# A change to a kernel

A Trainium2 kernel in Tile for eight cores. Each change is traced through the code before it is run; then its result is given, and at the end why.

## The reference

~~~python
import numpy as np
import jax
import jax.numpy as jnp
def _softmax(x, axis=-1):
    return jax.nn.softmax(x, axis=axis)
def _gelu(x):
    return jax.nn.gelu(x, approximate=True)
def _silu(x):
    return jax.nn.silu(x)
def _sigmoid(x):
    return jax.nn.sigmoid(x)
def _layernorm(x, axis=-1, eps=1e-05):
    m = jnp.mean(x, axis=axis, keepdims=True)
    v = jnp.var(x, axis=axis, keepdims=True)
    return (x - m) / jnp.sqrt(v + eps)
def _scatter_add(tgt, idx, src, axis=0):
    return tgt.at[idx].add(src)
def _segment_sum(src, seg, n):
    return jax.ops.segment_sum(src, seg, n)
kernel_name = 'mk_seq_postln_d1_jaxref_r8_4d3ddc'
def setup_float32(seed: int=0):
    np.random.seed(seed)
    _w = jnp.asarray
    def _L0_attn_setup():
        import jax, jax.numpy as jnp
        import numpy as np
        B, S, D_IN, D_OUT, H = (2, 256, 128, 128, 16)
        HD = D_OUT // H
        key = jax.random.key(0)
        ks = jax.random.split(key, 6)
        x = jax.random.normal(ks[0], (B, S, D_IN), jnp.float32)
        Wq = jax.random.normal(ks[1], (D_IN, D_OUT), jnp.float32) * 0.02
        Wk = jax.random.normal(ks[2], (D_IN, D_OUT), jnp.float32) * 0.02
        Wv = jax.random.normal(ks[3], (D_IN, D_OUT), jnp.float32) * 0.02
        Wo = jax.random.normal(ks[4], (D_OUT, D_OUT), jnp.float32) * 0.02
        bo = jax.random.normal(ks[5], (D_OUT,), jnp.float32) * 0.02
        return {'x': x, 'Wq': Wq, 'Wk': Wk, 'Wv': Wv, 'Wo': Wo, 'bo': bo}
    _L0_attn_in = _L0_attn_setup()
    def _L0_ffn_setup():
        import jax, jax.numpy as jnp
        import numpy as np
        B, N, D, E, MULT = (4, 256, 128, 8, 4)
        F = D * MULT
        def _top2_gate(xn, Wg):
            logits = jnp.einsum('bnd,ed->bne', xn, Wg)
            probs = jax.nn.softmax(logits, axis=-1)
            top1 = jnp.argmax(probs, axis=-1)
            t1v = jnp.take_along_axis(probs, top1[..., None], axis=-1)[..., 0]
            masked = jnp.where(jax.nn.one_hot(top1, probs.shape[-1], dtype=bool), -jnp.inf, probs)
            top2 = jnp.argmax(masked, axis=-1)
            t2v = jnp.take_along_axis(masked, top2[..., None], axis=-1)[..., 0]
            denom = t1v + t2v + 1e-09
            combine = jnp.stack([t1v / denom, t2v / denom], axis=-1)
            idx = jnp.stack([top1, top2], axis=-1)
            return (combine, idx)
        key = jax.random.key(0)
        ks = jax.random.split(key, 8)
        s_in = 1.0 / np.sqrt(D)
        s_hid = 1.0 / np.sqrt(F)
        return {'x': jax.random.normal(ks[0], (B, N, D), dtype=jnp.float32), 'gamma': jnp.ones((D,), dtype=jnp.float32), 'beta': jnp.zeros((D,), dtype=jnp.float32), 'Wg': jax.random.normal(ks[1], (E, D), dtype=jnp.float32) * s_in, 'W1': jax.random.normal(ks[2], (E, D, F), dtype=jnp.float32) * s_in, 'b1': jax.random.normal(ks[3], (E, F), dtype=jnp.float32) * 0.01, 'W2': jax.random.normal(ks[4], (E, F, D), dtype=jnp.float32) * s_hid, 'b2': jax.random.normal(ks[5], (E, D), dtype=jnp.float32) * 0.01}
    _L0_ffn_in = _L0_ffn_setup()
    _d = {'L0_attn_x': _L0_attn_in['x'], 'L0_attn_Wq': _L0_attn_in['Wq'], 'L0_attn_Wk': _L0_attn_in['Wk'], 'L0_attn_Wv': _L0_attn_in['Wv'], 'L0_attn_Wo': _L0_attn_in['Wo'], 'L0_attn_bo': _L0_attn_in['bo'], 'L0_ffn_gamma': _L0_ffn_in['gamma'], 'L0_ffn_beta': _L0_ffn_in['beta'], 'L0_ffn_Wg': _L0_ffn_in['Wg'], 'L0_ffn_W1': _L0_ffn_in['W1'], 'L0_ffn_b1': _L0_ffn_in['b1'], 'L0_ffn_W2': _L0_ffn_in['W2'], 'L0_ffn_b2': _L0_ffn_in['b2']}
    _x0 = _d['L0_attn_x']
    _d['L0_attn_x'] = jax.random.normal(jax.random.fold_in(jax.random.key(0), 1), (16, 512, 128), dtype=_x0.dtype)
    del _x0
    return _d
def reference_float32(L0_attn_x, L0_attn_Wq, L0_attn_Wk, L0_attn_Wv, L0_attn_Wo, L0_attn_bo, L0_ffn_gamma, L0_ffn_beta, L0_ffn_Wg, L0_ffn_W1, L0_ffn_b1, L0_ffn_W2, L0_ffn_b2):
    def _L0_attn_ref(x, Wq, Wk, Wv, Wo, bo):
        import jax, jax.numpy as jnp
        import numpy as np
        B, S, D_IN, D_OUT, H = (2, 256, 128, 128, 16)
        HD = D_OUT // H
        b, s, _ = x.shape
        def to_heads(t):
            return t.reshape(b, s, H, HD).transpose(0, 2, 1, 3)
        Q = to_heads(x @ Wq)
        K = to_heads(x @ Wk)
        V = to_heads(x @ Wv)
        scale = 1.0 / jnp.sqrt(jnp.asarray(HD, x.dtype))
        scores = jnp.einsum('bhqd,bhkd->bhqk', Q, K) * scale
        causal_mask = jnp.triu(jnp.ones((s, s), dtype=bool), k=1)
        scores = jnp.where(causal_mask, jnp.asarray(-1000000.0, scores.dtype), scores)
        weights = jax.nn.softmax(scores, axis=-1)
        attn = jnp.einsum('bhqk,bhkd->bhqd', weights, V)
        attn = attn.reshape(b, s, D_OUT)
        return attn @ Wo + bo
    def _L0_ffn_ref(x, gamma, beta, Wg, W1, b1, W2, b2):
        import jax, jax.numpy as jnp
        import numpy as np
        B, N, D, E, MULT = (4, 256, 128, 8, 4)
        F = D * MULT
        def _top2_gate(xn, Wg):
            logits = jnp.einsum('bnd,ed->bne', xn, Wg)
            probs = jax.nn.softmax(logits, axis=-1)
            top1 = jnp.argmax(probs, axis=-1)
            t1v = jnp.take_along_axis(probs, top1[..., None], axis=-1)[..., 0]
            masked = jnp.where(jax.nn.one_hot(top1, probs.shape[-1], dtype=bool), -jnp.inf, probs)
            top2 = jnp.argmax(masked, axis=-1)
            t2v = jnp.take_along_axis(masked, top2[..., None], axis=-1)[..., 0]
            denom = t1v + t2v + 1e-09
            combine = jnp.stack([t1v / denom, t2v / denom], axis=-1)
            idx = jnp.stack([top1, top2], axis=-1)
            return (combine, idx)
        residual = x
        mu = jnp.mean(x, axis=-1, keepdims=True)
        var = jnp.mean(jnp.square(x - mu), axis=-1, keepdims=True)
        xn = (x - mu) / jnp.sqrt(var + 1e-05) * gamma + beta
        combine, idx = _top2_gate(xn, Wg)
        n_expert = Wg.shape[0]
        onehot = jax.nn.one_hot(idx, n_expert, dtype=x.dtype)
        gates = jnp.einsum('bns,bnse->ebn', combine, onehot)
        def body(acc, params):
            w1, b1e, w2, b2e, g = params
            h = jax.nn.gelu(jnp.einsum('bnd,df->bnf', xn, w1) + b1e, approximate=True)
            y = jnp.einsum('bnf,fd->bnd', h, w2) + b2e
            return (acc + g[..., None] * y, None)
        out, _ = jax.lax.scan(body, jnp.zeros_like(x), (W1, b1, W2, b2, gates))
        return residual + out
    x = L0_attn_x
    x = _layernorm(x + _L0_attn_ref(x, L0_attn_Wq, L0_attn_Wk, L0_attn_Wv, L0_attn_Wo, L0_attn_bo), axis=-1)
    x = _layernorm(x + _L0_ffn_ref(x, L0_ffn_gamma, L0_ffn_beta, L0_ffn_Wg, L0_ffn_W1, L0_ffn_b1, L0_ffn_W2, L0_ffn_b2), axis=-1)
    return x
_drawn_inputs = setup_float32
def setup_float32(seed=0):
    import zlib
    import numpy as np
    out = dict(_drawn_inputs(seed))
    spreads = {'L0_ffn_gamma': (1.0, 0.2), 'L0_ffn_beta': (0.0, 0.1)}
    factors = {'L0_attn_Wq': 8.0,
     'L0_attn_Wk': 8.0,
     'L0_attn_Wv': 4.989,
     'L0_attn_Wo': 4.59,
     'L0_ffn_b1': 22.705,
     'L0_ffn_b2': 8.0}
    for name, (base, spread) in spreads.items():
        noise = np.random.default_rng([zlib.crc32(name.encode()), seed]).standard_normal(out[name].shape)
        drawn = base * np.exp(spread * noise) if base else spread * noise
        out[name] = jnp.asarray(drawn.astype(out[name].dtype))
    for name, factor in factors.items():
        out[name] = (out[name] * factor).astype(out[name].dtype)
    return out
def setup_inputs():
    return {k: jnp.asarray(v).astype(jnp.bfloat16) for k, v in setup_float32(0).items()}
def reference(**inputs):
    out = reference_float32(**{k: v.astype(jnp.float32) for k, v in inputs.items()})
    return jax.tree.map(lambda v: v.astype(jnp.bfloat16), out)
~~~

## The kernel

This version passes the check below.

~~~python
from contextlib import ExitStack
import ml_dtypes
import numpy as np
import concourse.bass as bass
import concourse.tile as tile
from concourse import mybir
from concourse.libnrt import (
    PhysicalAddress,
    get_dma_mask_from_physical,
    logical_to_physical_core_id,
)
BF = mybir.dt.bfloat16
F32 = mybir.dt.float32
ALU = mybir.AluOpType
ACT = mybir.ActivationFunctionType
AX = mybir.AxisListType
ET = mybir.EngineType
_N_CORES = 8
EPS = 1e-5
NB, S, D = 2, 512, 128
H, HD = 16, 8
E, F = 8, 512
def input_shard_spec():
    return {"L0_attn_x": (("core_a", "core_b", "hbm"), None, None)}
def _const_tables():
    p = np.arange(128)
    ident = np.eye(128, dtype=np.float32)
    maskv = (p[:, None] // 32 == np.arange(32)[None, :] // 8).astype(np.float32)
    tri = (np.arange(32)[None, :] >= p[:, None] % 32).astype(np.float32)
    maskk = np.repeat(((p[:, None] % 32) // 8 == np.arange(4)[None, :]), 32, axis=1).astype(np.float32)
    hsel = (p[:, None] // 8 == np.arange(16)[None, :]).astype(np.float32)
    q = p[:, None, None] + 128 * np.arange(4)[None, :, None]
    causal = np.where(np.arange(512)[None, None, :] <= q, 0.0, -1e30).astype(np.float32).reshape(128, 2048)
    return np.concatenate([ident, maskk, maskv, tri, hsel], axis=1).astype(ml_dtypes.bfloat16), causal.astype(ml_dtypes.bfloat16)
UNITS = [[0]] + [[i, 16 - i] for i in range(1, 8)] + [[8]]
STEPS = [(kbs, pr) for kbs in UNITS for pr in range(2)]
SCALE = float(1.0 / np.sqrt(8.0))
SAFE = 75.0
def kernel(tc: tile.TileContext, ins: dict, outs: list) -> None:
    nc = tc.nc
    cbf_np, causal_np = _const_tables()
    cbf_d = nc.inline_tensor(cbf_np, name="cbf")
    causal_d = nc.inline_tensor(causal_np, name="causal")
    with ExitStack() as ctx:
        _body(tc, nc, ctx, ins, outs[0], cbf_d, causal_d)
def _body(tc, nc, ctx, ins, out, cbf_d, causal_d):
    x = ins["L0_attn_x"]
    V, P, A, T = nc.vector, nc.gpsimd, nc.scalar, nc.tensor
    const = ctx.enter_context(tc.sbuf_pool(name="const", bufs=1))
    work = ctx.enter_context(tc.sbuf_pool(name="work", bufs=2))
    ptp = ctx.enter_context(tc.sbuf_pool(name="ptp", bufs=9))
    hp = ctx.enter_context(tc.sbuf_pool(name="hp", bufs=5))
    drp = ctx.enter_context(tc.tile_pool(name="drp", bufs=2, space=bass.MemoryType.DRAM))
    ps_m = ctx.enter_context(tc.psum_pool(name="ps_m", bufs=2))
    actx = ctx.enter_context(ExitStack())
    ps_sc = actx.enter_context(tc.psum_pool(name="ps_sc", bufs=2, reuse_waits="tile"))
    ps_nd = actx.enter_context(tc.psum_pool(name="ps_nd", bufs=1, reuse_waits="tile"))
    ctx.enter_context(tc.manual_schedule())
    x_sb = [const.tile([128, 4, D], BF, name=f"x_sb{b}") for b in range(NB)]
    cbf = const.tile([128, 336], BF, name="cbf_sb")
    wq = const.tile([128, 128], BF, name="wq")
    wk = const.tile([128, 128], BF, name="wk")
    wv = const.tile([128, 128], BF, name="wv")
    wo = const.tile([128, 128], BF, name="wo")
    nc.sync.dma_start(out=x_sb[0][:], in_=x[0].rearrange("(p t) d -> p t d", t=4))
    A.dma_start(out=cbf[:], in_=cbf_d[:])
    nc.sync.dma_start(out=wk[:], in_=ins["L0_attn_Wk"][:])
    A.dma_start(out=wq[:], in_=ins["L0_attn_Wq"][:])
    nc.sync.dma_start(out=wv[:], in_=ins["L0_attn_Wv"][:])
    nc.sync.dma_start(out=x_sb[1][:], in_=x[1].rearrange("(p t) d -> p t d", t=4))
    nc.sync.dma_start(out=wo[:], in_=ins["L0_attn_Wo"][:])
    ident = cbf[:, 0:128]
    maskk = cbf[:, 128:256].rearrange("p (j c) -> p j c", j=4)
    maskv = cbf[:, 256:288]
    tri = cbf[:, 288:320]
    hsel = cbf[:, 320:336]
    dummy = const.tile([128, 512], BF, name="dummy")
    V.memset(dummy[:], 0.0)
    warm = const.tile([128, 1], F32, name="warm")
    V.memset(warm[:], 0.0)
    A.activation(warm[:], warm[:], ACT.Tanh)
    A.activation(warm[:], warm[:], ACT.Exp)
    hones = const.tile([16, 1], BF, name="hones")
    V.memset(hones[:], 1.0)
    nhalf = const.tile([128, 8], F32, name="nhalf")
    P.memset(nhalf[:], -0.5)
    bo_bc = const.tile([128, D], BF, name="bo_bc")
    P.dma_start(out=bo_bc[:], in_=ins["L0_attn_bo"][:].partition_broadcast(128))
    gam = const.tile([128, 1], BF, name="gam")
    bet = const.tile([128, 1], BF, name="bet")
    P.dma_start(out=gam[:], in_=ins["L0_ffn_gamma"][:].rearrange("(d o) -> d o", o=1))
    P.dma_start(out=bet[:], in_=ins["L0_ffn_beta"][:].rearrange("(d o) -> d o", o=1))
    wg = const.tile([8, 128], BF, name="wg")
    P.dma_start(out=wg[:], in_=ins["L0_ffn_Wg"][:])
    b1sb = const.tile([32, 128], BF, name="b1sb")
    P.dma_start(out=b1sb[:], in_=ins["L0_ffn_b1"].rearrange("e (c p) -> (e c) p", p=128))
    b2sb = const.tile([8, 128], BF, name="b2sb")
    P.dma_start(out=b2sb[:], in_=ins["L0_ffn_b2"][:])
    w1 = const.tile([128, E, F], BF, name="w1")
    w2 = const.tile([128, E, 4, D], BF, name="w2")
    for e in range(0, E, 2):
        nc.sync.dma_start(out=w1[:, e:e + 2, :], in_=ins["L0_ffn_W1"][e:e + 2].rearrange("e d f -> d e f"))
        nc.sync.dma_start(out=w2[:, e:e + 2], in_=ins["L0_ffn_W2"][e:e + 2].rearrange("e (c p) d -> p e c d", p=128))
    xb = [const.tile([128, 4, D], F32, name=f"xb{b}") for b in range(NB)]
    qt = [const.tile([128, S], BF, name=f"qt{b}") for b in range(NB)]
    xt = [const.tile([128, S], BF, name=f"xt{b}") for b in range(NB)]
    kbd = [const.tile([128, 16, 4, 32], BF, name=f"kbd{b}") for b in range(NB)]
    vbd = [const.tile([128, 16, 4, 32], BF, name=f"vbd{b}") for b in range(NB)]
    wgt = const.tile([128, 8], BF, name="wgt")
    b1t = const.tile([128, 32], F32, name="b1t")
    gt = [const.tile([128, 4, 8], F32, name=f"gt{b}") for b in range(NB)]
    x2 = [const.tile([128, 4, D], F32, name=f"x2{b}") for b in range(NB)]
    xnt = [const.tile([128, S], BF, name=f"xnt{b}") for b in range(NB)]
    acc = [const.tile([128, 4, D], F32, name=f"acc{b}") for b in range(NB)]
    attnT = [const.tile([128, 16, 32], BF, name=f"attnT{b}") for b in range(NB)]
    PIECES = [(0, 0, 4), (1, 0, 2), (1, 2, 4)]
    mine = [const.tile([128, hi - lo, D], BF, name=f"mine{k}") for k, (_, lo, hi) in enumerate(PIECES)]
    recv = [const.tile([128, _N_CORES, hi - lo, D], BF, name=f"recv{k}") for k, (_, lo, hi) in enumerate(PIECES)]
    def prep_small():
        t = ps_m.tile([128, 512], BF, name="misc")
        T.transpose(t[:, 0:8], wg[:], ident[0:8, 0:8])
        T.transpose(t[:, 8:40], b1sb[:], ident[0:32, 0:32])
        V.tensor_copy(out=wgt[:], in_=t[:, 0:8])
        V.tensor_copy(out=b1t[:], in_=t[:, 8:40])
    def prep_xt(b):
        t = ps_m.tile([128, 4, 128], BF, name="misc")
        for i in range(4):
            T.transpose(t[:, i], x_sb[b][:, i, :], ident)
        V.tensor_copy(out=xt[b][:].rearrange("d (p t) -> d t p", t=4), in_=t[:])
    kt = [const.tile([128, 16, 32], BF, name=f"kt{b}") for b in range(NB)]
    def evac(eng, o, i):
        if eng is A:
            A.copy(out=o, in_=i)
        else:
            eng.tensor_copy(out=o, in_=i)
    def prep_k(b, eng):
        t = ps_m.tile([128, 512], F32, name="misc")
        T.matmul(t[:], wk[:], xt[b][:], start=True, stop=True)
        evac(eng, kt[b][:].rearrange("p k c -> p (k c)"), t[:])
    def prep_kbd(b, k4, eng):
        eng.tensor_tensor(out=kbd[b][:, k4 * 4:k4 * 4 + 4], in0=kt[b][:, k4 * 4:k4 * 4 + 4].unsqueeze(2).to_broadcast([128, 4, 4, 32]),
                          in1=maskk.unsqueeze(1).to_broadcast([128, 4, 4, 32]), op=ALU.mult)
    def prep_q(b, eng):
        t = ps_m.tile([128, 512], F32, name="misc")
        T.matmul(t[:], wq[:], xt[b][:], start=True, stop=True)
        evac(eng, qt[b][:], t[:])
    def prep_v(b, k4):
        t = ps_m.tile([128, 512], F32, name="misc")
        for i in range(4):
            kb = k4 * 4 + i
            for j in range(4):
                T.matmul(t[32 * j:32 * j + 32, i * 128:(i + 1) * 128], xt[b][:, kb * 32:kb * 32 + 32], wv[:],
                         start=True, stop=True, skip_group_check=True)
        V.tensor_tensor(out=vbd[b][:, k4 * 4:k4 * 4 + 4].rearrange("p k g c -> p (k g) c"),
                        in0=t[:].rearrange("p (a c) -> p a c", c=32),
                        in1=maskv.unsqueeze(1).to_broadcast([128, 16, 32]), op=ALU.mult)
    sct, ptt, ndt = {}, {}, {}
    def wid(kbs):
        return sum(512 - 32 * kb for kb in kbs)
    def att_s(b, n):
        kbs, pr = STEPS[n]
        sc = ps_sc.tile([128, 2, 512], F32, name="sc")
        c0 = 0
        for kb in kbs:
            w = 512 - 32 * kb
            for gi in range(2):
                g = pr * 2 + gi
                T.matmul(sc[:, gi, c0:c0 + w], kbd[b][32 * g:32 * g + 32, kb].rearrange("p j c -> p (j c)"),
                         qt[b][32 * g:32 * g + 32, 32 * kb:512], start=True, stop=True)
            c0 += w
        pt = ptp.tile([128, 2, 512], BF, name="pt")
        A.activation(pt[:, :, 0:c0], sc[:, :, 0:c0], ACT.Exp, scale=SCALE)
        ptt[b, n] = pt
    def att_tri(b, n):
        kbs, pr = STEPS[n]
        pt = ptt[b, n]
        c0 = 0
        for kb in kbs:
            V.tensor_tensor(out=pt[:, :, c0:c0 + 32], in0=pt[:, :, c0:c0 + 32],
                            in1=tri.unsqueeze(1).to_broadcast([128, 2, 32]), op=ALU.mult)
            c0 += 512 - 32 * kb
    def att_pv(b, u):
        kbs = UNITS[u]
        pts = [ptt.pop((b, 2 * u + pr)) for pr in range(2)]
        if b not in ndt:
            ndt[b] = [ps_nd.tile([128, S], F32, name=f"nd{i}") for i in range(2)]
        if u and not (b == 0 and 3 <= u <= 6):
            for g in range(4):
                T.matmul(ndt[b][0][32 * g:32 * g + 32, 0:320], dummy[:, 0:32], dummy[:, 0:320], start=False, stop=False,
                         skip_group_check=True)
        c0 = 0
        for kb in kbs:
            w = 512 - 32 * kb
            for half in range(2):
                for g in range(4):
                    dn = half ^ (g // 2)
                    lhs = maskv if dn else vbd[b][:, kb, g, :]
                    T.matmul(ndt[b][dn][32 * g:32 * g + 32, 32 * kb:512], lhs, pts[g // 2][:, g % 2, c0:c0 + w],
                             start=kb == 0, stop=kb == 8, skip_group_check=True)
            c0 += w
    rect, att_t, scr = {}, {}, {}
    def att_norm(b):
        num, den = ndt[b]
        dt_ = work.tile([128, 16, 4, 8], F32, name="dent")
        rc = work.tile([128, 16, 4], F32, name="rc")
        rec = work.tile([128, S], F32, name="rec")
        at = work.tile([128, 16, 32], BF, name="at")
        scr[b] = drp.tile([128, S], BF, name="scr")
        V.transpose(dt_[:].rearrange("p k j d -> p (k j d)"), den[:])
        V.reciprocal(rc[:], dt_[:, :, :, 0])
        V.transpose(rec[:].rearrange("p (k j d) -> p k j d", j=4, d=8), rc[:].unsqueeze(3).to_broadcast([128, 16, 4, 8]))
        yield
        V.tensor_tensor(out=at[:].rearrange("p i q -> p q i"), in0=num[:].rearrange("p (q i) -> p q i", i=16),
                        in1=rec[:].rearrange("p (q i) -> p q i", i=16), op=ALU.mult)
        nc.sync.dma_start(out=scr[b][:], in_=at[:].rearrange("p i q -> p (i q)"))
        src = scr[b][:].rearrange("(h d) (q c) -> d q h c", d=8, c=32)
        for i in range(8):
            eng = P if i % 3 == 2 else nc.sync
            eng.dma_start(out=attnT[b][i::8], in_=src[i])
        yield
    xdone, accd = set(), set()
    phase = ["att"]
    guarded = []
    def w(us):
        n = us / 0.93 if phase[0] == "att" else us * 1.5 / 0.571
        for _ in range(max(1, round(n))):
            yield
    def ffn_pre(b):
        pj = ps_m.tile([128, 4, D], F32, name="misc")
        av = attnT[b][:].rearrange("p h c -> p (h c)")
        for t in range(4):
            T.matmul(pj[:, t], av[:, t::4], wo[:], start=True, stop=True)
        z = work.tile([128, 4, D], F32, name="z")
        V.tensor_tensor(out=z[:], in0=pj[:], in1=xb[b][:], op=ALU.add)
        st = work.tile([128, 4, 6], F32, name="st")
        mv = work.tile([128, 4, 2], F32, name="mv")
        for i in range(4):
            V.bn_stats(st[:, i], z[:, i])
        for i in range(4):
            V.bn_aggr(mv[:, i], st[:, i])
        vv = work.tile([128, 2, 4], F32, name="vv")
        V.tensor_scalar(vv[:, 0], mv[:, :, 1], EPS, None, op0=ALU.add)
        V.tensor_scalar(vv[:, 1], mv[:, :, 1], 1.0 + EPS, EPS * EPS, op0=ALU.mult, op1=ALU.add)
        rr = work.tile([128, 2, 4], F32, name="rr")
        for k in (1, 0):
            P.tensor_tensor(out=rr[:, k], in0=vv[:, k], in1=nhalf[:, 0:4], op=ALU.pow)
        r1x2 = work.tile([128, 4], F32, name="r1x2")
        P.tensor_scalar(r1x2[:], rr[:, 0], 2.0, None, op0=ALU.mult)
        for i in range(4):
            P.tensor_scalar(x2[b][:, i], z[:, i], mv[:, i, 0:1], r1x2[:, i:i + 1], op0=ALU.subtract, op1=ALU.mult)
        yield from w(3.0)
        xh = work.tile([128, 4, D], BF, name="xh")
        for i in range(4):
            V.tensor_scalar(xh[:, i], z[:, i], mv[:, i, 0:1], rr[:, 1, i:i + 1], op0=ALU.subtract, op1=ALU.mult)
        yield from w(1.2)
        t = ps_m.tile([128, 512], BF, name="misc")
        for i in range(4):
            T.transpose(t[:, i * 128:(i + 1) * 128], xh[:, i, :], ident)
        V.tensor_scalar(xnt[b][:], t[:], gam[:], bet[:], op0=ALU.mult, op1=ALU.add)
        xdone.add(b)
        while not guarded:
            yield
        yield from w(1.2)
        lg = ps_m.tile([128, 4, 8], F32, name="misc")
        for i in range(4):
            T.matmul(lg[:, i], xnt[b][:, i * 128:(i + 1) * 128], wgt[:], start=True, stop=True)
        lgs = work.tile([128, 4, 8], F32, name="lgs")
        V.tensor_copy(out=lgs[:], in_=lg[:])
        m8 = work.tile([128, 4, 8], F32, name="m8")
        for i in range(4):
            V.max(m8[:, i], lgs[:, i])
        ex = work.tile([128, 4, 8], F32, name="ex")
        V.tensor_tensor(out=ex[:], in0=lgs[:], in1=m8[:, :, 0:1].to_broadcast([128, 4, 8]), op=ALU.subtract)
        msk = work.tile([128, 4, 8], F32, name="msk")
        V.tensor_tensor(out=msk[:], in0=lgs[:], in1=m8[:, :, 1:2].to_broadcast([128, 4, 8]), op=ALU.is_ge)
        yield from w(1.5)
        A.activation(ex[:], ex[:], ACT.Tanh, scale=0.5)
        yield from w(0.5)
        V.tensor_scalar(ex[:], ex[:], -1.0, 1.0, op0=ALU.mult, op1=ALU.add)
        V.reciprocal(ex[:], ex[:])
        V.tensor_scalar(ex[:], ex[:], 2.0, -1.0, op0=ALU.mult, op1=ALU.add)
        zs = work.tile([128, 4], F32, name="zs")
        V.tensor_reduce(zs[:], ex[:], axis=AX.X, op=ALU.add)
        V.tensor_tensor(out=ex[:], in0=ex[:], in1=msk[:], op=ALU.mult)
        ts = work.tile([128, 4], F32, name="ts")
        V.tensor_reduce(ts[:], ex[:], axis=AX.X, op=ALU.add)
        V.scalar_tensor_tensor(ts[:], zs[:], 1e-9, ts[:], op0=ALU.mult, op1=ALU.add)
        V.reciprocal(ts[:], ts[:])
        V.tensor_tensor(out=gt[b][:], in0=ex[:], in1=ts[:].unsqueeze(2).to_broadcast([128, 4, 8]), op=ALU.mult)
        gtb = work.tile([128, 4, 8], BF, name="gtb")
        V.tensor_copy(out=gtb[:], in_=gt[b][:])
        yield from w(2.6)
        t = ps_m.tile([128, 512], BF, name="misc")
        for i in range(4):
            T.transpose(t[0:8, i * 128:(i + 1) * 128], gtb[:, i, :], ident)
        gtt = work.tile([8, S], BF, name="gtt")
        V.tensor_copy(out=gtt[:], in_=t[0:8, :])
        yield from w(0.8)
        t = ps_m.tile([128, 4, D], F32, name="misc")
        for i in range(4):
            T.matmul(t[:, i], gtt[:, i * 128:(i + 1) * 128], b2sb[:], start=True, stop=True)
        V.tensor_tensor(out=acc[b][:], in0=t[:], in1=x2[b][:], op=ALU.add)
        accd.add(b)
        yield
    htt = {}
    def moe_up(b, e, c):
        if c == 0:
            htt[b, e] = hp.tile([128, 4, S], BF, name="ht")
        ht = htt[b, e]
        hps = mpool[0].tile([128, 512], F32, name="hps")
        T.matmul(hps[:], w1[:, e, c * 128:(c + 1) * 128], xnt[b][:], start=True, stop=True)
        A.activation(ht[:, c], hps[:], ACT.Gelu_apprx_tanh, bias=b1t[:, e * 4 + c:e * 4 + c + 1])
    yt = {}
    def moe_down(b, e, i):
        ht = htt[b, e]
        if i == 0:
            yt[0] = mpool[1].tile([128, 4, D], F32, name="y")
        y = yt[0]
        for c in range(4):
            T.matmul(y[:, i], ht[:, c, i * 128:(i + 1) * 128], w2[:, e, c], start=c == 0, stop=c == 3)
        if i == 3:
            pend.append((b, e, y, range(4)))
    pend = []
    def combine(b, e, y, ks):
        for k in ks:
            V.scalar_tensor_tensor(acc[b][:, k], y[:, k], gt[b][:, k, e:e + 1], acc[b][:, k], op0=ALU.mult, op1=ALU.add)
    def flush():
        while pend and pend[0][0] in accd:
            combine(*pend.pop(0))
    def warmup(n, cols):
        for _ in range(n):
            T.matmul(wps[0][:, 0:cols], dummy[:, 0:128], dummy[:, 0:cols], start=True, stop=True, skip_group_check=True)
    def ln_stats(k, st, mv):
        b, lo, hi = PIECES[k]
        for i in range(lo, hi):
            V.bn_stats(st[:, i], acc[b][:, i])
            V.bn_aggr(mv[:, i], st[:, i])
    def ln_rstd(k, mv):
        b, lo, hi = PIECES[k]
        n = hi - lo
        v3 = work.tile([128, 4], F32, name="v3")
        V.tensor_scalar(v3[:, 0:n], mv[:, lo:hi, 1], EPS, None, op0=ALU.add)
        r3 = work.tile([128, 4], F32, name="r3")
        P.tensor_tensor(out=r3[:, 0:n], in0=v3[:, 0:n], in1=nhalf[:, 0:n], op=ALU.pow)
        return r3
    def ln_apply(k, mv, r3):
        b, lo, hi = PIECES[k]
        for i in range(lo, hi):
            V.tensor_scalar(mine[k][:, i - lo], acc[b][:, i], mv[:, i, 0:1], r3[:, i - lo:i - lo + 1], op0=ALU.subtract, op1=ALU.mult)
    def final_ln(k):
        st = work.tile([128, 4, 6], F32, name="stf")
        mv = work.tile([128, 4, 2], F32, name="mvf")
        ln_stats(k, st, mv)
        r3 = ln_rstd(k, mv)
        yield from w(2.0)
        ln_apply(k, mv, r3)
        yield
    def last_expert(cc):
        b, e = 1, E - 1
        ht = htt[b, e]
        ys = [mpool[0].tile([128, 512], F32, name="hps") for _ in range(4)]
        for c in range(4):
            for i in range(4):
                T.matmul(ys[i][:, 0:D], ht[:, c, i * 128:(i + 1) * 128], w2[:, e, c], start=c == 0, stop=c == 3)
        st = work.tile([128, 4, 6], F32, name="stf")
        mv = work.tile([128, 4, 2], F32, name="mvf")
        rs = {}
        for k in (1, 2):
            for i in range(*PIECES[k][1:]):
                V.scalar_tensor_tensor(acc[b][:, i], ys[i][:, 0:D], gt[b][:, i, e:e + 1], acc[b][:, i], op0=ALU.mult, op1=ALU.add)
                V.bn_stats(st[:, i], acc[b][:, i])
                V.bn_aggr(mv[:, i], st[:, i])
            rs[k] = ln_rstd(k, mv)
        for k in (1, 2):
            ln_apply(k, mv, rs[k])
            send(cc, k)
    def send(cc, k):
        b, lo, hi = PIECES[k]
        recv_sem = cc.sems[k]
        for arm in tc.SwitchCoreId(engines=[ET.Pool, ET.SP], n=128):
            rank = arm.logical % 8
            root = logical_to_physical_core_id(arm.logical - rank, arm.node_id_4)
            ra = PhysicalAddress.from_phys(root, node_id=arm.node_id_4)
            if rank != 0:
                mask = get_dma_mask_from_physical(arm.pa.phys, root)
                cc.remote_dma(recv[k][:, rank], mine[k][:], remote_sem=recv_sem, pid=ra.pnc,
                              routing_id=ra.rid, dma_engine_mask=mask)
            else:
                if k == 0:
                    cc.wait_entry_barrier(synchronizes=[r[:] for r in recv])
                o = out.rearrange("(r b) (p t) d -> b p r t d", b=NB, t=4)[b][:, :, lo:hi].rearrange("p r t d -> p r (t d)")
                nc.sync.dma_start(out=o[:, 0], in_=mine[k][:].rearrange("p t d -> p (t d)"))
                total = 0
                for r in range(1, 8):
                    src = logical_to_physical_core_id(arm.logical + r, arm.node_id_4)
                    total += bin(get_dma_mask_from_physical(src, root)).count("1")
                cc.wait_inc(recv_sem, total, acquire=[recv[k][:]])
                nc.sync.dma_start(out=o[:, 1:8], in_=recv[k][:, 1:8].rearrange("p r t d -> p r (t d)"))
    mpool = []
    order = [0, 3, 1, 2]
    def prep1():
        prep_small()
        yield
        prep_xt(1)
        yield
        prep_k(1, V)
        yield
        prep_q(1, V)
        for k4 in order:
            prep_kbd(1, k4, P)
        yield
        for k4 in order:
            yield from until(lambda: cur[0][1] % 2 == 1)
            prep_v(1, k4)
            yield
    nrm = const.tile([16, NB, 2], F32, name="nrm")
    def guard_norms(b):
        for k, src in enumerate((qt[b][:], kt[b][:].rearrange("p k c -> p (k c)"))):
            sq = work.tile([128, S], BF, name="sq")
            V.tensor_tensor(out=sq[:], in0=src, in1=src, op=ALU.mult)
            yield from w(1.5)
            t = ps_m.tile([128, 512], F32, name="misc")
            T.matmul(t[0:16, :], hsel, sq[:], start=True, stop=True)
            V.tensor_reduce(nrm[:, b, k:k + 1], t[0:16, :], axis=AX.X, op=ALU.max)
            yield
    flag = const.tile([1, 1], mybir.dt.int32, name="flag")
    def guard_flag():
        safe = work.tile([16, NB], F32, name="safe")
        safeb = work.tile([16, NB], BF, name="safeb")
        V.tensor_tensor(out=safe[:], in0=nrm[:, :, 0], in1=nrm[:, :, 1], op=ALU.mult)
        V.tensor_scalar(safeb[:], safe[:], float((SAFE / SCALE) ** 2), None, op0=ALU.is_le)
        yield from w(1.0)
        t = ps_m.tile([128, 512], F32, name="misc")
        for b in range(NB):
            T.matmul(t[0:1, 0:1], safeb[:, b:b + 1], hones[:], start=b == 0, stop=b == 1)
        V.tensor_scalar(flag[:], t[0:1, 0:1], float(16 * NB) - 0.5, None, op0=ALU.is_lt)
        yield
    def exact_attention(b):
        cm = xpool[0].tile([128, 4, S], BF, name="cm")
        nc.sync.dma_start(out=cm[:].rearrange("p a k -> p (a k)"), in_=causal_d[:])
        if b == 0:
            raw = drp.tile([H, S, HD], BF, name="raw")
        vt = xpool[0].tile([128, 4, 128], BF, name="vt")
        for kt_ in range(4):
            t = ps_m.tile([128, 512], F32, name="misc")
            T.matmul(t[:, 0:128], xt[b][:, kt_ * 128:(kt_ + 1) * 128], wv[:], start=True, stop=True)
            V.tensor_copy(out=vt[:, kt_], in_=t[:, 0:128])
        with tc.For_i(0, 4) as qb:
            ot = xpool[0].tile([128, H * HD], BF, name="ot")
            with tc.For_i(0, 4) as j:
                k4 = xpool[0].tile([32, 4, S], BF, name="k4")
                q4 = xpool[0].tile([32, 4, 128], BF, name="q4")
                for g in range(4):
                    V.tensor_copy(out=k4[:, g].rearrange("p (k o c) -> p k o c", o=1, c=32), in_=kbd[b][32 * g:32 * g + 32, :, bass.ds(j, 1), :])
                    V.tensor_copy(out=q4[:, g], in_=qt[b][32 * g:32 * g + 32, bass.ds(qb * 128, 128)])
                with tc.For_i(0, 4) as g:
                    hs = bass.ds(j * 8 + g * 32, 8)
                    sp = ps_sc.tile([128, 2, 512], F32, name="sc")
                    T.matmul(sp[:, 0], q4[:].rearrange("p g q -> p (g q)")[:, bass.ds(g * 128, 128)],
                             k4[:].rearrange("p g k -> p (g k)")[:, bass.ds(g * 512, 512)], start=True, stop=True)
                    sm = xpool[0].tile([128, S], F32, name="sm")
                    V.scalar_tensor_tensor(sm[:], sp[:, 0], SCALE, cm[:].rearrange("p a k -> p (a k)")[:, bass.ds(qb * 512, 512)],
                                           op0=ALU.mult, op1=ALU.add)
                    nm = xpool[0].tile([128, 2], F32, name="nm")
                    V.tensor_reduce(nm[:, 0:1], sm[:], axis=AX.X, op=ALU.max)
                    V.tensor_scalar(nm[:, 0:1], nm[:, 0:1], -1.0, None, op0=ALU.mult)
                    pe = xpool[0].tile([128, S], BF, name="pe")
                    A.activation(pe[:], sm[:], ACT.Exp, bias=nm[:, 0:1])
                    V.tensor_reduce(nm[:, 1:2], pe[:], axis=AX.X, op=ALU.add)
                    V.reciprocal(nm[:, 1:2], nm[:, 1:2])
                    tp = ps_m.tile([128, 512], BF, name="misc")
                    for c in range(4):
                        T.transpose(tp[:, c * 128:(c + 1) * 128], pe[:, c * 128:(c + 1) * 128], ident)
                    pts = xpool[0].tile([128, S], BF, name="pts")
                    V.tensor_copy(out=pts[:], in_=tp[:])
                    op = ps_m.tile([128, 512], F32, name="misc")
                    for c in range(4):
                        T.matmul(op[:, 0:8], pts[:, c * 128:(c + 1) * 128], vt[:, c, hs], start=c == 0, stop=c == 3)
                    V.tensor_scalar(ot[:, hs], op[:, 0:8], nm[:, 1:2], None, op0=ALU.mult)
            if b == 0:
                nc.sync.dma_start(out=raw[:].rearrange("h q d -> q h d")[bass.ds(qb * 128, 128)],
                                  in_=ot[:].rearrange("p (h d) -> p h d", h=H))
            else:
                tp = ps_m.tile([128, 512], BF, name="misc")
                T.transpose(tp[:, 0:128], ot[:], ident)
                V.tensor_copy(out=ndt[1][0][:, bass.ds(qb * 128, 128)], in_=tp[:, 0:128])
        if b == 1:
            V.memset(ndt[1][1][:], 1.0)
            return
        rt = xpool[0].tile([128, 4, 128], BF, name="rt")
        nc.sync.dma_start(out=rt[:], in_=raw[:].rearrange("h q d -> (h q d)").rearrange("(t p c) -> p t c", p=128, c=128))
        tp = ps_m.tile([128, 512], BF, name="misc")
        for t in range(4):
            T.transpose(tp[:, t * 128:(t + 1) * 128], rt[:, t, :], ident)
        V.tensor_copy(out=attnT[0][:].rearrange("p h c -> p (h c)"), in_=tp[:])
    xpool = [ctx.enter_context(tc.sbuf_pool(name="xpool", bufs=1))]
    def until(f):
        while not f():
            yield
    cur = [None]
    ndt[0] = [ps_nd.tile([128, S], F32, name=f"nd{i}") for i in range(2)]
    wps = [ndt[0][0]]
    warmup(6, 512)
    prep_xt(0)
    warmup(1, 512)
    tk = ps_m.tile([128, 16, 32], F32, name="misc")
    tkf = tk[:].rearrange("p k c -> p (k c)")
    T.matmul(tkf, wk[:], xt[0][:], start=True, stop=True)
    V.tensor_tensor(out=kbd[0][:, 0:4], in0=tk[:, 0:4].unsqueeze(2).to_broadcast([128, 4, 4, 32]),
                    in1=maskk.unsqueeze(1).to_broadcast([128, 4, 4, 32]), op=ALU.mult)
    prep_q(0, A)
    A.copy(out=kt[0][:].rearrange("p k c -> p (k c)"), in_=tkf)
    warmup(2, 512)
    for k4 in order[1:]:
        prep_kbd(0, k4, P)
    for b in range(NB):
        P.tensor_tensor(out=xb[b][:], in0=x_sb[b][:], in1=bo_bc[:].unsqueeze(1).to_broadcast([128, 4, D]), op=ALU.add)
    jobs = []
    def tick():
        for q in list(jobs):
            while q:
                try:
                    next(q[0])
                    break
                except StopIteration:
                    q.pop(0)
            if not q:
                jobs.remove(q)
    def idle(n):
        for _ in range(n):
            yield
    seq = [(b, n) for b in range(NB) for n in range(18)]
    vat = {0: 0, 3: 3, 5: 1, 7: 2}
    for idx, (b, n) in enumerate(seq):
        att_s(b, n)
        if b == 0 and n in vat:
            prep_v(0, vat[n])
        cur[0] = (b, n)
        if b == 0 and n in (1, 2):
            warmup(2, 512)
        if (b, n) == (0, 6):
            jobs.append([prep1()])
        tick()
        if idx:
            att_tri(*seq[idx - 1])
        if n % 2 == 1 and idx > 1:
            pb, pn = seq[idx - 2]
            if (b, n) not in ((1, 3), (1, 5)):
                att_pv(pb, pn // 2)
        if (b, n) == (1, 1):
            jobs.append([att_norm(0), idle(8), ffn_pre(0)])
        if (b, n) == (0, 16):
            jobs.append([guard_norms(0), guard_norms(1), guard_flag()])
        if b == 1 and n in (5, 6):
            att_pv(1, n - 5)
    att_tri(*seq[-1])
    att_pv(1, 8)
    while 0 not in xdone:
        tick()
    rflag = nc.values_load(flag[0:1, 0:1], min_val=0, max_val=1)
    with tc.If(rflag > 0):
        for b in range(NB):
            exact_attention(b)
        xdone.discard(0)
        redo = ffn_pre(0)
        while 0 not in xdone:
            next(redo)
    guarded.append(True)
    for _ in att_norm(1):
        pass
    actx.close()
    mpool.append(ctx.enter_context(tc.psum_pool(name="ps_h", bufs=4, reuse_waits="tile")))
    mpool.append(ctx.enter_context(tc.psum_pool(name="ps_y", bufs=2, reuse_waits="tile")))
    ups = [(b, e, c) for b in range(NB) for e in range(E) for c in range(4)]
    phase[0] = "moe"
    for _ in range(13):
        moe_up(*ups.pop(0))
        tick()
    jobs.append([idle(4), ffn_pre(1)])
    def moe(k):
        b, e, i = k // 32, (k // 4) % 8, k % 4
        while ups and 64 - len(ups) - k < max(6, 13 - k // 5):
            moe_up(*ups.pop(0))
        if i == 0:
            while len(pend) > 1:
                flush()
                if len(pend) > 1:
                    tick()
        moe_down(b, e, i)
        flush()
        if k == 34:
            jobs.append([final_ln(0)])
        tick()
        flush()
    for k in range(56):
        moe(k)
    with tc.collective(replica_groups=[list(range(8))], shared_outs=[r[:] for r in recv], sems=3) as cc:
        send(cc, 0)
        for k in range(56, 60):
            moe(k)
        last_expert(cc)
~~~

## The check

Each version is built for the chip and then run in the instruction-level simulator with its race detector on. The run must end, and the outputs must be finite and agree with the reference within bounds. A version can fail by a data race, a semaphore race, a deadlock, NaN or inf, wrong values, a read of memory that it has not written, or a refusal by the build. The simulator fills memory that was never written with NaN and refuses most reads of bytes that still belong to an earlier tile. Tile gives a tile its slot at its first write; tiles of one tag take their slots in the order in which the code first writes them, while other ready work may be reordered; a deadlock over slots is found when the kernel is built.

## Change 1, to the kernel above

~~~diff
--- before.py
+++ after.py
@@ -358,21 +358,32 @@
     def last_expert(cc):
         b, e = 1, E - 1
         ht = htt[b, e]
-        ys = [mpool[0].tile([128, 512], F32, name="hps") for _ in range(4)]
+        ys = [ps_m.tile([128, 512], F32, name="misc") for _ in range(2)]
+        ys += [mpool[1].tile([128, 4, D], F32, name="y")[:].rearrange("p t d -> p (t d)"), mpool[0].tile([128, 512], F32, name="hps")]
         for c in range(4):
             for i in range(4):
                 T.matmul(ys[i][:, 0:D], ht[:, c, i * 128:(i + 1) * 128], w2[:, e, c], start=c == 0, stop=c == 3)
         st = work.tile([128, 4, 6], F32, name="stf")
         mv = work.tile([128, 4, 2], F32, name="mvf")
-        rs = {}
+        rs, nb = {}, {}
         for k in (1, 2):
-            for i in range(*PIECES[k][1:]):
+            rng = range(*PIECES[k][1:])
+            for i in rng:
                 V.scalar_tensor_tensor(acc[b][:, i], ys[i][:, 0:D], gt[b][:, i, e:e + 1], acc[b][:, i], op0=ALU.mult, op1=ALU.add)
+            for i in rng:
                 V.bn_stats(st[:, i], acc[b][:, i])
+            for i in rng:
                 V.bn_aggr(mv[:, i], st[:, i])
             rs[k] = ln_rstd(k, mv)
         for k in (1, 2):
-            ln_apply(k, mv, rs[k])
+            lo, hi = PIECES[k][1:]
+            nb[k] = work.tile([128, 2], F32, name="nb")
+            V.scalar_tensor_tensor(nb[k][:], mv[:, lo:hi, 0], -1.0, rs[k][:, 0:2], op0=ALU.mult, op1=ALU.mult)
+            for i in range(lo, hi):
+                if k == 2 and i == 2:
+                    V.tensor_scalar(mine[k][:, i - lo], acc[b][:, i], mv[:, i, 0:1], rs[k][:, i - lo:i - lo + 1], op0=ALU.subtract, op1=ALU.mult)
+                else:
+                    A.activation(mine[k][:, i - lo], acc[b][:, i], ACT.Identity, scale=rs[k][:, i - lo:i - lo + 1], bias=nb[k][:, i - lo:i - lo + 1])
             send(cc, k)
     def send(cc, k):
         b, lo, hi = PIECES[k]
~~~

### Trace

1. The hunks, in order.
 - `ys`: four `hps` tiles from `mpool[0]` (ps_h, bufs=4) become two `misc` tiles from `ps_m` (bufs=2), one `y` tile from `mpool[1]` (ps_y, bufs=2) viewed as [128, 512], and one `hps` tile.
 - `rs, nb = {}, {}` adds a dict; the loop over i is split in three (combine, bn_stats, bn_aggr).
 - `nb[k]`: new work tile [128, 2] F32, tag `nb`, bufs=2, written by VectorE.
 - Apply: for k=1 both rows, and for k=2 row i=3, go to ScalarE as `ACT.Identity` with pointer scale and bias; k=2, i=2 stays on VectorE.

2. PSUM space. ps_m has 2 banks, ps_h 4, ps_y 2: 8 banks after `actx.close()`. No tag is new in PSUM: `misc`, `y` and `hps` all exist. A `misc` tile [128,512] F32 is 2 KiB, one bank; `y` [128,4,128] F32 is 2 KiB. No growth.

3. Slots of `misc`. Who holds the two slots when `last_expert` runs? The last `misc` users are in `ffn_pre(1)`: pj, t (xh transposes), lg, t (gates), t (b2). Each is evacuated by a VectorE instruction in the same segment. Has `ffn_pre(1)` finished tracing by then? If it had not, `acc[1]` would lack its seed and `flush` would hold every b=1 entry. Ticks: the job is queued after 13 moe_ups, `idle(4)` first. `w(us)` in the moe phase yields round(us*1.5/0.571) times: 3.0 gives 8, 1.2 gives 3, 3 again, 1.5 gives 4, 0.5 gives 1, 2.6 gives 7, 0.8 gives 2. Sum 28, plus 4 idle, plus the last yield: about 33 ticks. `moe(k)` ticks once for each k, 60 in total, so it ends near k=32. `guarded` is already true. The `while len(pend) > 1` loop only adds ticks. So ffn_pre(1) is complete, and both misc slots are releasable once its readers finish.

4. Does another generator take `misc` later? `final_ln(0)` takes new tiles only from `work`. It is appended at k==34, yields round(2.0*1.5/0.571)=5 times and once more at its end, and ends near k=40. At that point acc[0] must carry all its combines: k=31 appends (0,7), flush pops it as 0 is in accd. This part is unchanged.

5. Slots of `y`. `moe(k)` for k in 32..59 covers b=1, e=0..6; at i==0 a fresh `y` is taken. The y for e=6 (k=56..59) is appended to `pend` at k=59, then `flush()` runs `combine` since 1 is in accd. Is pend empty before last_expert? `flush` empties it while accd holds. So the combine for (1,6) is traced before last_expert, and the y for e=5 was combined earlier. With bufs=2, the new `y` takes e=5's slot, which is released by VectorE's combine. No cycle: that combine depends on matmuls earlier in order.

6. Slot of `hps`. `ups` must be empty, so that ht for (1,7) is complete. At k=56..59: 64-len(ups)-k < max(6, 13-k//5); 13-11=2, so 6; issued reaches min(64, k+6)=64 by k=58. All 64 moe_ups are traced, `htt[1,7]` has its four chunks. The one new `hps` takes the slot of an earlier up, released by its Gelu.

7. First writes in order: the tag order is ys[0] misc, ys[1] misc, ys[2] y, ys[3] hps, each written at c=0 with i=0..3. Does the code order match tile() order? Yes for misc: i=0 then i=1. All four are written by TensorE in order; none waits on a later one.

8. `yt[0]` is untouched by the new `y`. The rearranged view: `mpool[1].tile(...)[:].rearrange("p t d -> p (t d)")` yields an AP; `ys[i][:, 0:D]` slices an AP of [128,512] to [128,128], as `tkf` is itself such an AP used as an operand. Indexing an AP again with a slice is the form `ident[0:8, 0:8]` uses. The other ys are tiles. The tile object of ys[2] is not kept in a Python variable; does release depend on lifetime? The language states a release is generated per tile depending on all its accessors, not on Python references.

9. Accumulation groups: four groups are open at once, one per bank, c outer. Each has start at c==0 and stop at c==3. The Trainium skill's PSUM page says a first matmul's clear covers one 2 KiB bank on the written quadrants; four separate banks (2 misc, 1 y, 1 hps), so no group clears another's bits. Only columns 0:128 are written and read.

10. Split loop. For k=1: rng 0,1; combine i=0, i=1, then bn_stats 0,1, then bn_aggr 0,1, then `ln_rstd(1, mv)`, which reads mv[:, 0:2, 1]. For k=2: rows 2,3. `st[:, i]` and `mv[:, i]` are distinct per i; every read has a writer before it. Reordering preserves data.

11. `rs[k][:, 0:2]`: r3 is [128,4], written on 0:n with n=2. The `r3`/`v3` tags have bufs=2: final_ln(0) used one, then rs[1], rs[2]. rs[2] takes final_ln(0)'s slot or the next; rs[1] and rs[2] are the two latest, so both live. mv and st: `stf`, `mvf` bufs=2, fine. No third r3 arrives.

12. `nb`: `V.scalar_tensor_tensor(nb, mv[:, lo:hi, 0], -1.0, rs[:, 0:2], mult, mult)` gives (-mean)·rstd over shape [128,2]: mv[:, 0:2, 0] is [128,2] with step 2; matching. All in SBUF at partition 0, so the two inputs start in one quadrant. Two allocations, two slots. Bytes: 8 per partition times 2, padded to at most 128 B each; growth is small. Does the SBUF remain in bounds? The total cannot be formed cheaply, and growth of 16 to 256 B is minor.

13. Identity: out = scale·acc + bias = rstd·acc - mean·rstd = (acc-mean)·rstd. Index check: bias column i-lo, scale column i-lo; for k=2, i=3: column 1, row 3 of mv sits at nb column 1. Correct. The write to `mine[k][:, i-lo]` is BF in SBUF; input F32 SBUF. ScalarE takes [128,1] pointer scale and bias, as the skill's ScalarE page states. Both are F32. Cancellation: mean is a fraction of the std for a layernorm input of this scale; fp32 rounding is far below bf16.

14. Is `Identity` in the table set loaded? The skill says cheap functions (relu, copy, identity) are in every set as filler and that a load is placed where needed. No wrong result, at worst a load.

15. `mine[2]` is now written by two engines, row 0 by VectorE, row 1 by ScalarE. `send` reads `mine[k][:]` through `cc.remote_dma` on Pool and `nc.sync.dma_start` on SP, inside `tc.SwitchCoreId(engines=[ET.Pool, ET.SP])`. Tile derives the semaphores from the access history, so the DMA needs waits on both engines. Could a wait count be limited on the switch? For k=1 only ScalarE wrote it. Each send also waits on what earlier code already showed: one producer engine before, two now for k=2. Tile emits waits per processor, so two are expressible.

16. Sending order: the loop now traces apply(1), send(1), apply(2), send(2) as before. ScalarE and VectorE are not among the switch's engines, so apply(2) is not fenced by send(1). Semaphores `cc.sems[1]`, `cc.sems[2]` and the counts are unchanged.

17. Bank collisions: VectorE reads ys[0] while TensorE writes others in different banks; each `ys[i]` is one tile per bank, and VectorE's combine waits for that tile's c==3 matmul. ScalarE does not touch PSUM here; its last Gelu into ht reads another hps slot. No same-bank pair is left unordered.

18. Weighing. The riskiest new accesses are the reuse of `misc` while ffn_pre(1) could still hold it, closed by the tick count of step 3 against 60 ticks, and the new two-engine writers of `mine[2]`, closed by Tile's tracking. No fault was found in shapes, slots or values; what remains is a builder restriction not visible in the printed lines. The forecast is a pass.

Verdict before the run: it passes the check (chance of passing: 88 in 100).

### Result

The version passed the check.

## Why change 1 passed

A near version gave wrong values:

~~~text
AssertionError: relative error 2.776482e-02 > 2e-2
assert 0.027764821421837404 < 0.02
~~~

From that version to this one:

~~~diff
--- before.py
+++ after.py
@@ -359,8 +359,9 @@
         b, e = 1, E - 1
         ht = htt[b, e]
-        y = mpool[1].tile([128, 4, D], F32, name="y")
+        ys = [ps_m.tile([128, 512], F32, name="misc") for _ in range(2)]
+        ys += [mpool[1].tile([128, 4, D], F32, name="y")[:].rearrange("p t d -> p (t d)"), mpool[0].tile([128, 512], F32, name="hps")]
         for c in range(4):
             for i in range(4):
-                T.matmul(y[:, i], ht[:, c, i * 128:(i + 1) * 128], w2[:, e, c], start=c == 0, stop=c == 3, skip_group_check=True)
+                T.matmul(ys[i][:, 0:D], ht[:, c, i * 128:(i + 1) * 128], w2[:, e, c], start=c == 0, stop=c == 3)
         st = work.tile([128, 4, 6], F32, name="stf")
         mv = work.tile([128, 4, 2], F32, name="mvf")
@@ -369,5 +370,5 @@
             rng = range(*PIECES[k][1:])
             for i in rng:
-                V.scalar_tensor_tensor(acc[b][:, i], y[:, i], gt[b][:, i, e:e + 1], acc[b][:, i], op0=ALU.mult, op1=ALU.add)
+                V.scalar_tensor_tensor(acc[b][:, i], ys[i][:, 0:D], gt[b][:, i, e:e + 1], acc[b][:, i], op0=ALU.mult, op1=ALU.add)
             for i in rng:
                 V.bn_stats(st[:, i], acc[b][:, i])
~~~

The place most easily broken is the PSUM accumulation in `last_expert`. Its loop runs `c` outside and `i` inside, so four groups are open together. On the skill's PSUM page a matmul with the start flag clears the written bits of the whole 2 KiB bank on the quadrants it writes, and a later matmul overwrites where the bit is clear. The passing version gives each group its own bank: two `misc`, one `y`, one `hps`, each 2 KiB. A start on `ys[1]` therefore cannot touch `ys[0]`.

The near version put all four groups in one `y` bank, with `T.matmul(y[:, i], ..., start=c == 0, stop=c == 3, skip_group_check=True)`. At c=0 the starts for i=1, 2 and 3 clear the bits of the groups before them. At c=1, i=0, 1 and 2 find clear bits and overwrite; only i=3 adds. The 128-token groups i=0, 1 and 2 of `b = 1` on each core thus lose the c=0 part of expert 7, which is 128 of its 512 hidden columns.

That gives finite, slightly wrong values, fitting `relative error 2.776482e-02 > 2e-2`. The message names no instruction; the cause follows from the PSUM rule and these lines. No run of the near version without `skip_group_check=True` is shown.

On a chip. No chip run of this version is shown, and a pass in the simulator leaves that open.

The trace in hindsight. The forecast was right. Step 9 decided it: "four separate banks (2 misc, 1 y, 1 hps), so no group clears another's bits". The recounts hold: 28 yields, 33 ticks, 64 ups issued by k=58, 2+4+2 banks. Step 18 ranks `misc` reuse and the two writers of `mine[2]` as riskiest, while the near version broke where step 9 looked. Step 12 left the SBUF total unformed, and step 15 rested on builder behaviour that is not printed, including which engine issues `cc.remote_dma`; step 13's small mean was a guess. The pass shows only that none of these did harm in the build and the simulator; it does not say which engine issues `cc.remote_dma` or how small the mean is.

To carry over. When a change interleaves several PSUM accumulation groups, check that no two open groups that each use a start flag share a bank and quadrant, even on disjoint columns; `skip_group_check=True` is no evidence that they are safe.
